# Reordering of four engine queues around projections, gating and the expert tail, with the last two expert outputs summed in PSUM

A Trainium2 kernel in raw Bass, reviewed for correctness before it was run.

## The reference

~~~python
import numpy as np
import jax
import jax.numpy as jnp
def _softmax(x, axis=-1):
    return jax.nn.softmax(x, axis=axis)
def _gelu(x):
    return jax.nn.gelu(x, approximate=True)
def _silu(x):
    return jax.nn.silu(x)
def _sigmoid(x):
    return jax.nn.sigmoid(x)
def _layernorm(x, axis=-1, eps=1e-05):
    m = jnp.mean(x, axis=axis, keepdims=True)
    v = jnp.var(x, axis=axis, keepdims=True)
    return (x - m) / jnp.sqrt(v + eps)
def _scatter_add(tgt, idx, src, axis=0):
    return tgt.at[idx].add(src)
def _segment_sum(src, seg, n):
    return jax.ops.segment_sum(src, seg, n)
kernel_name = 'mk_xattn_ffn_d1_seqx_r8_773ff0'
def setup_inputs(seed: int=0):
    np.random.seed(seed)
    _w = jnp.asarray
    def _rec_inputs():
        import jax
        import jax.numpy as jnp
        _rk = jax.random.key(seed)
        x = -0.0002928 + 1 * jax.random.normal(jax.random.fold_in(_rk, 1), (8, 128, 128), jnp.float32)
        _lenS = 128 - jax.random.randint(jax.random.fold_in(_rk, 7), (8,), 0, max(1, 128 // 4) + 1, jnp.int32)
        _lenS2 = 128 - jax.random.randint(jax.random.fold_in(_rk, 8), (8,), 0, max(1, 128 // 4) + 1, jnp.int32)
        _ctx_1024P = jax.random.normal(jax.random.fold_in(_rk, 11), (8, 16, 128), jnp.float32)
        _ctx_1024c = jax.random.dirichlet(jax.random.fold_in(_rk, 511), 0.3 * jnp.ones((16,), jnp.float32), (8, 128))
        _ctx_1024t = jnp.einsum('bsk,bkd->bsd', _ctx_1024c, _ctx_1024P)
        _ctx_1024t = _ctx_1024t * jax.lax.rsqrt(jnp.mean(jnp.square(_ctx_1024t)) + 1e-12) * 0.953939
        ctx_1024 = -1.39393e-06 + 0.999914 * (_ctx_1024t + 0.3 * jax.random.normal(jax.random.fold_in(_rk, 611), (8, 128, 128), jnp.float32))
        return (x, ctx_1024)
    x, ctx_1024 = _rec_inputs()
    def _L0_xattn_setup():
        import jax, jax.numpy as jnp
        import numpy as np
        D_MODEL = 128
        NUM_HEADS = 16
        D_K = D_MODEL // NUM_HEADS
        key = jax.random.key(seed)
        ks = jax.random.split(key, 11)
        B, S, D = (2, 256, D_MODEL)
        s = 1.0 / np.sqrt(D)
        return {'query': jax.random.normal(ks[0], (B, S, D), jnp.float32), 'key': jax.random.normal(ks[1], (B, S, D), jnp.float32), 'value': jax.random.normal(ks[2], (B, S, D), jnp.float32), 'Wq': jax.random.normal(ks[3], (D, D), jnp.float32) * s, 'bq': jnp.zeros((D,), jnp.float32), 'Wk': jax.random.normal(ks[4], (D, D), jnp.float32) * s, 'bk': jnp.zeros((D,), jnp.float32), 'Wv': jax.random.normal(ks[5], (D, D), jnp.float32) * s, 'bv': jnp.zeros((D,), jnp.float32), 'Wo': jax.random.normal(ks[6], (D, D), jnp.float32) * s, 'bo': jnp.zeros((D,), jnp.float32)}
    _L0_xattn_all = _L0_xattn_setup()
    _L0_xattn_in = {k: v for k, v in _L0_xattn_all.items() if k in ('Wq', 'bq', 'Wk', 'bk', 'Wv', 'bv', 'Wo', 'bo')}
    del _L0_xattn_all
    def _L0_ffn_setup():
        import jax, jax.numpy as jnp
        import numpy as np
        E = 8
        K = 2
        C = 128
        F = 256
        EPS = 1e-05
        key = jax.random.key(seed)
        ks = jax.random.split(key, 6)
        x = jax.random.normal(ks[0], (2, 128, C), dtype=jnp.float32)
        ln_gamma = 1.0 + 0.02 * jax.random.normal(ks[1], (C,), dtype=jnp.float32)
        ln_beta = 0.02 * jax.random.normal(ks[2], (C,), dtype=jnp.float32)
        gate_w = jax.random.normal(ks[3], (E, C), dtype=jnp.float32) / np.sqrt(C)
        w1 = jax.random.normal(ks[4], (E, F, C), dtype=jnp.float32) / np.sqrt(C)
        w2 = jax.random.normal(ks[5], (E, C, F), dtype=jnp.float32) / np.sqrt(F)
        return {'x': x, 'ln_gamma': ln_gamma, 'ln_beta': ln_beta, 'gate_w': gate_w, 'w1': w1, 'w2': w2}
    _L0_ffn_all = _L0_ffn_setup()
    _L0_ffn_in = {k: v for k, v in _L0_ffn_all.items() if k in ('ln_gamma', 'ln_beta', 'gate_w', 'w1', 'w2')}
    del _L0_ffn_all
    return {'x': x, 'ctx_1024': ctx_1024, 'L0_xattn_Wq': _L0_xattn_in['Wq'], 'L0_xattn_bq': _L0_xattn_in['bq'], 'L0_xattn_Wk': _L0_xattn_in['Wk'], 'L0_xattn_bk': _L0_xattn_in['bk'], 'L0_xattn_Wv': _L0_xattn_in['Wv'], 'L0_xattn_bv': _L0_xattn_in['bv'], 'L0_xattn_Wo': _L0_xattn_in['Wo'], 'L0_xattn_bo': _L0_xattn_in['bo'], 'L0_ffn_ln_gamma': _L0_ffn_in['ln_gamma'], 'L0_ffn_ln_beta': _L0_ffn_in['ln_beta'], 'L0_ffn_gate_w': _L0_ffn_in['gate_w'], 'L0_ffn_w1': _L0_ffn_in['w1'], 'L0_ffn_w2': _L0_ffn_in['w2']}
def reference(x, ctx_1024, L0_xattn_Wq, L0_xattn_bq, L0_xattn_Wk, L0_xattn_bk, L0_xattn_Wv, L0_xattn_bv, L0_xattn_Wo, L0_xattn_bo, L0_ffn_ln_gamma, L0_ffn_ln_beta, L0_ffn_gate_w, L0_ffn_w1, L0_ffn_w2):
    import jax
    import jax.numpy as jnp
    def _L0_xattn_ref(query, key, value, Wq, bq, Wk, bk, Wv, bv, Wo, bo):
        import jax, jax.numpy as jnp
        import numpy as np
        D_MODEL = 128
        NUM_HEADS = 16
        D_K = D_MODEL // NUM_HEADS
        B, S, D = query.shape
        H, Dk = (NUM_HEADS, D_K)
        q = (query @ Wq + bq).reshape(B, S, H, Dk).transpose(0, 2, 1, 3)
        k = (key @ Wk + bk).reshape(B, S, H, Dk).transpose(0, 2, 1, 3)
        v = (value @ Wv + bv).reshape(B, S, H, Dk).transpose(0, 2, 1, 3)
        scores = jnp.einsum('bhqd,bhkd->bhqk', q, k) / jnp.sqrt(jnp.float32(Dk))
        attn = jax.nn.softmax(scores, axis=-1)
        out = jnp.einsum('bhqk,bhkd->bhqd', attn, v)
        out = out.transpose(0, 2, 1, 3).reshape(B, S, D)
        return out @ Wo + bo
    def _L0_ffn_ref(x, ln_gamma, ln_beta, gate_w, w1, w2):
        import jax, jax.numpy as jnp
        import numpy as np
        E = 8
        K = 2
        C = 128
        F = 256
        EPS = 1e-05
        B, T, Cc = x.shape
        xf = x.reshape(-1, Cc)
        mu = jnp.mean(xf, axis=-1, keepdims=True)
        var = jnp.var(xf, axis=-1, keepdims=True)
        rn = (xf - mu) * jax.lax.rsqrt(var + EPS) * ln_gamma + ln_beta
        logits = rn @ gate_w.T
        probs = jax.nn.softmax(logits, axis=-1)
        rw, sel = jax.lax.top_k(probs, K)
        comb = jnp.sum(jax.nn.one_hot(sel, E, dtype=xf.dtype) * rw[..., None], axis=1)
        h = jax.nn.gelu(jnp.einsum('nc,efc->enf', xf, w1), approximate=False)
        y = jnp.einsum('enf,ecf->enc', h, w2)
        out = jnp.einsum('enc,ne->nc', y, comb)
        return out.reshape(B, T, Cc)
    x = x + _L0_xattn_ref(_layernorm(x, axis=-1), ctx_1024, ctx_1024, L0_xattn_Wq, L0_xattn_bq, L0_xattn_Wk, L0_xattn_bk, L0_xattn_Wv, L0_xattn_bv, L0_xattn_Wo, L0_xattn_bo)
    x = x + _L0_ffn_ref(_layernorm(x, axis=-1), L0_ffn_ln_gamma, L0_ffn_ln_beta, L0_ffn_gate_w, L0_ffn_w1, L0_ffn_w2)
    return x
_drawn_inputs = setup_inputs
def setup_inputs(seed=0):
    import zlib
    import numpy as np
    out = dict(_drawn_inputs(seed))
    spreads = {'L0_xattn_bq': (0.0, 0.1),
     'L0_xattn_bk': (0.0, 2.0),
     'L0_xattn_bv': (0.0, 0.1),
     'L0_xattn_bo': (0.0, 0.1)}
    factors = {'L0_ffn_ln_gamma': 25.774, 'L0_ffn_ln_beta': 17.638}
    for name, (base, spread) in spreads.items():
        noise = np.random.default_rng([zlib.crc32(name.encode()), seed]).standard_normal(out[name].shape)
        drawn = base * np.exp(spread * noise) if base else spread * noise
        out[name] = jnp.asarray(drawn.astype(out[name].dtype))
    for name, factor in factors.items():
        out[name] = (out[name] * factor).astype(out[name].dtype)
    return out
~~~

## The kernel before

This version passed the check below.

Parts that the change does not touch are left out, as marked.

~~~python
from contextlib import ExitStack
import concourse.bass as bass
from concourse import mybir
F32 = mybir.dt.float32
F32R = mybir.dt.float32r
BF16 = mybir.dt.bfloat16
I32 = mybir.dt.int32
ALU = mybir.AluOpType
ACT = mybir.ActivationFunctionType
AX_X = mybir.AxisListType.X
P = 128
B, S, D = 8, 128, 128
H, DK = 16, 8
G = H // 2
E, F = 8, 256
FH = F // P
EPS = 1e-5
POOL_HI, POOL_MID = 2, 4
SEGS = 6
K_SEG_PART = (0, 1, 2, 0, 1, 0)
Q_SEG_PART = (0, 0, 0, 1, 1, 2)
VW = DK + 1
WIN = 128
VCOLS = H * VW + WIN - VW
HALF = 4
CH = 2
CB = B // CH
N = CB * S
UNITS = E * CH
def build(nc, x, ctxT, pack_k, pack_v, row, w1T, w2T, ones, comb_d, out):
    with ExitStack() as ctx:
        def sb(name, shape, dt=F32):
            return ctx.enter_context(nc.sbuf_tensor(name, shape, dt))
        def sem(name):
            return ctx.enter_context(nc.semaphore(name))
# ... lines 36 to 98 left out
        ps = ctx.enter_context(nc.psum_tensor("ps", [P, 8, 512], F32))
# ... lines 100 to 166 left out
        GATE_STEPS, GATE_EXP = 14, 7
        @block.sync
        def _(sp):
            x_v = x.rearrange("b s d -> s b d")
            for h in range(2):
# ... lines 172 to 177 left out
                if h == 0:
                    sp.dma_start(pv[:, :], pack_v).then_inc(in_pv, 16)
                    sp.dma_start(rw[:, :], row.broadcast_to([P, 2 * D + E * E])).then_inc(in_rw, 16)
            sp.dma_start(w1_raw[:, :, :], w1T.rearrange("e c f -> c e f")).then_inc(w1_in, 16)
            def segments(part, res, seg_part, h, hi, rst, lo, fill, done, others=(), wants=(0, 1, 2)):
                for want in wants:
                    s_ready = (hi, rst, lo)[want]
# ... lines 185 to 220 left out
            for ch in range(CH):
# ... lines 222 to 224 left out
                for pair in range(E // 2):
# ... lines 226 to 229 left out
                    sp.dma_start(cb[:, a, :].rearrange("p e n -> p (e n)"),
                                 src.broadcast_to([P, 2 * N])).then_inc(cb_in, 16)
                    sp.wait_ge(cb_in, 16 * (n + 1))
            out_v = out.rearrange("b s d -> s b d")
            for ch in range(CH):
                sp.wait_ge(acc_done, ch + 1)
                sp.dma_start(out_v[:, CB * ch:CB * (ch + 1), :], x_all[:, CB * ch:CB * (ch + 1), :]).then_inc(out_done, 16)
            sp.wait_ge(out_done, 16 * CH)
        @block.gpsimd
        def _(pool):
            steps = [0]
            def chained(ins, t=None):
                steps[0] += 1
                ins.then_inc(pool_step, 1)
                pool.wait_ge(pool_step, steps[0])
            for i, value in enumerate((EPS, -0.5, -1.0)):
                nc.gpsimd.memset(consts[:, i, :], value).then_inc(filled_c, 1)
            pool.wait_ge(filled_c, 3)
            nc.gpsimd.memset(q_res[:, :, 0:HALF, :].bitcast(I32), 0).then_inc(filled_q, 1)
            def inv_root(w, var, count):
# ... lines 250 to 254 left out
            def root1(h):
                pool.wait_ge(mv1_done, HALF * (h + 1))
                inv_root(half1(rs1, h), mv1[:, HALF * h:HALF * (h + 1), 1], chained).then_inc(rstd1_done, 1)
            root1(0)
            nc.gpsimd.memset(v_res[:, 0:HALF, :], 1.0).then_inc(filled_v, 1)
            nc.gpsimd.memset(k_res[:, :, HALF:B, :].bitcast(I32), 0).then_inc(filled_k, 1)
            pool.wait_ge(filled_k, 2)
            for j in range(2):
                nc.gpsimd.dma_start(k_res[64 * j + 6:64 * j + 8, :, :, :], ones).then_inc(in_kones, 16)
            root1(1)
            for s, part_ready in ((POOL_HI, hi_done[1]), (POOL_MID, mid_done[1])):
                pool.wait_ge(part_ready, 1)
                nc.gpsimd.dma_start(q_res[s:P:DK, :, 0:HALF, :].rearrange("p g b n -> p g (b n)"),
                                    q_part[:, Q_SEG_PART[s], 0:HALF * S]).then_inc(stack_qp, 16)
            nc.gpsimd.memset(q_res[:, :, HALF:B, :].bitcast(I32), 0).then_inc(filled_q, 1)
            nc.gpsimd.memset(v_res[:, HALF:B, :], 1.0).then_inc(filled_v, 1)
            nc.gpsimd.memset(ones_mat[:, :], 1.0).then_inc(filled_1, 1)
            pool.wait_ge(xn_done, B)
            pool.wait_ge(in_rw, 16)
            nc.gpsimd.tensor_tensor(x_all[:, :, :], x_all[:, :, :],
                                    bo_sb.rearrange("p (o d) -> p o d", o=1).broadcast_to([P, B, D]),
                                    ALU.add).then_inc(xb_done, 1)
            nc.gpsimd.memset(y_T[:, :, :], 0.0).then_inc(filled_y, 1)
            def split(hi, lo, raw, n, done):
                nc.gpsimd.tensor_copy(hi, raw).then_inc(wh_done, 1)
                pool.wait_ge(wh_done, n)
                nc.gpsimd.tensor_tensor(lo, raw, hi, ALU.subtract).then_inc(done, 1)
            def split1(e):
                split(w1_hi[:, e, :], w1_lo[:, e, :], w1_raw[:, e, :], e + 1, w1_done)
            def split2(e):
                a = bass.ds(e, 1)
                split(w2_hi[:, a, :, :], w2_lo[:, a, :, :], w2_raw[:, a, :, :], e + (E + 1), w2_done)
            pool.wait_ge(w1_in, 16)
            for e in range(E):
                split1(e)
            pool.wait_ge(w2_in, 16)
            for e in range(E // 2):
                split2(e)
            base = steps[0]
            CHAIN2 = 3
            def root2(t, c):
                u = c % 2
                b = both(t, c)
                pool.wait_ge(mv2_done, b + 1)
                k = [0]
                def count(ins):
                    k[0] += 1
                    ins.then_inc(pool_step, 1)
                    pool.wait_ge(pool_step, b * CHAIN2 + (base + k[0]))
                count(inv_root(rs2[u], mv2[u][:, 1:2], count))
                count(nc.gpsimd.tensor_tensor(rs2[u][:, 2, :], mv2[u][:, 0:1], consts[:, 2, 0:1], ALU.mult))
                nc.gpsimd.tensor_tensor(rs2[u][:, 3, :], rs2[u][:, 2, :], rs2[u][:, 1, :], ALU.mult)\
                    .then_inc(rstd2_done, 1)
                assert k[0] == CHAIN2, k[0]
            def x_lo(t, c):
                b = both(t, c)
                pool.wait_ge(xT_sb, b + 1)
                nc.gpsimd.tensor_tensor(xf_lo[:, bass.ds(b * S, S)], xf_T[:, bass.ds(b * S, S)], xf_hi[:, bass.ds(b * S, S)],
                                        ALU.subtract).then_inc(xlo_done, 1)
            def root3(b0, b1):
                pool.wait_ge(mv3_done, b1)
                inv_root(rs3[:, :, b0:b1], mv3[:, b0:b1, 1], chained).then_inc(rstd3_done, 1)
            last = B // 2 - 1
            root2(0, 0)
            with pool.Fori(0, B // 4) as t:
                for c in range(1, 3):
                    root2(t, c)
                    split2(2 * t + (c + E // 2 - 1))
                    x_lo(t, c - 1)
            steps[0] = base + (B // 2 + 1) * CHAIN2
            root3(0, CB)
            base += 1
            root2(last, -1)
            x_lo(last, -2)
            root2(last, 0)
            x_lo(last, -1)
            root2(last, 1)
            steps[0] = base + B * CHAIN2
            x_lo(last, 0)
            root3(CB, B - 1)
            root3(B - 1, B)
            x_lo(last, 1)
            def add_up(t, u, ch):
                k = 2 * t + u
                pool.wait_ge(yw_done, k + 1)
                after(pool, yT_done, k)
                nc.gpsimd.tensor_tensor(y_T[:, ch, :], y_w[u][:, :], y_T[:, ch, :], ALU.add).then_inc(yT_done, 1)
            pool.wait_ge(filled_y, 1)
            for u in range(2):
                add_up(0, u, 0)
            for ch in range(CH):
                with pool.Fori(max(1, E // 2 * ch), E // 2 * (ch + 1)) as t:
                    for u in range(2):
                        add_up(t, u, ch)
        @block.scalar
        def _(act):
            def hi_part(n, bank, bias, part, h):
                act.wait_ge(proj_done[n], 1)
                nc.scalar.activation(part[:, 0, HALF * S * h:HALF * S * (h + 1)], ps[:, bank, :], ACT.Identity,
                                     bias=bias).then_inc(hi_done[n], 1)
            def mid_part(n, part, h):
                act.wait_ge(rest_done[n], 1)
                nc.scalar.activation(part[:, 1, HALF * S * h:HALF * S * (h + 1)], rest[:, n, :],
                                     ACT.Identity).then_inc(mid_done[n], 1)
            def xnT_copy(h):
                act.wait_ge(xnT_done, h + 1)
                nc.scalar.activation(xn_T[:, HALF * S * h:HALF * S * (h + 1)], ps[:, 1 + 4 * h, :],
                                     ACT.Identity).then_inc(xnT_sb, 1)
            act.wait_ge(filled_c, 1)
            nc.scalar.activation(warm[:, :], consts[:, 0, 0:1], ACT.Exp).then_inc(warm_done, 1)
            act.wait_ge(in_pk, 16)
            hi_part(0, 0, bk_sb, k_part, 0)
            xnT_copy(0)
            mid_part(0, k_part, 0)
            hi_part(1, 2, bq_sb, q_part, 0)
            mid_part(1, q_part, 0)
            def exps(t, c, h):
                b = both(t, c)
                act.wait_ge(t_done, 2 * b + h + 1)
# ... lines 374 to 376 left out
            def second_norm(t, c):
                b = both(t, c)
                act.wait_ge(rstd2_done, b + 1)
                nc.scalar.activation(xf[c % 2][:, :], x_all[:, b, :], ACT.Identity, scale=rs2[c % 2][:, 1, :],
                                     bias=rs2[c % 2][:, 3, :]).then_inc(xf_done, 1)
            def rows_out(t, c):
                b = both(t, c)
# ... lines 384 to 386 left out
            def oT_copy(t, c):
                b = both(t, c)
                act.wait_ge(oT_done, b + 1)
                nc.scalar.activation(o_T[c % 2][:, :], ps_oT, ACT.Identity).then_inc(oT_sb, 1)
            def x_T(t, c):
                b = both(t, c)
                act.wait_ge(xT_done, b + 1)
                nc.scalar.activation(xf_hi[:, bass.ds(b * S, S)], ps_xT, ACT.Identity).then_inc(xhi_done, 1)
                nc.scalar.activation(xf_T[:, bass.ds(b * S, S)], ps_xT, ACT.Identity).then_inc(xT_sb, 1)
            def k_copy(t, c, h):
                after(act, t_done, 2 * (both(t, c) - 2) + h + 1)
                a = slice(4 * h, 4 * h + 4)
                nc.scalar.activation(k_st[c % 2][:, a, :], k_res[:, a, both(t, c), :], ACT.Identity)\
                    .then_inc(kst_done, 1)
            def exp_gate(ch):
                a = slice(CB * ch, CB * (ch + 1))
                act.wait_ge(gate_step, GATE_STEPS * ch + GATE_EXP)
                nc.scalar.activation(pr[:, a, :], lg[:, 0, a, :], ACT.Exp).then_inc(lexp_done, 1)
            hi_part(2, 4, bk_sb, k_part, 1)
            act.wait_ge(stack_k[0], 16 * SEGS)
            act.wait_ge(in_kones, 32)
            k_copy(0, 0, 0)
            k_copy(0, 0, 1)
            xnT_copy(1)
            mid_part(2, k_part, 1)
            k_copy(0, 1, 0)
            k_copy(0, 1, 1)
            hi_part(3, 5, bq_sb, q_part, 1)
            rows_out(0, 0)
            def step(t, c, b):
                if b == B - 1:
                    exp_gate(0)
                exps(t, c, 0)
                if b + 1 < B:
                    rows_out(t, c + 1)
                if b == 0:
                    mid_part(3, q_part, 1)
                if b + 2 < B:
                    if b == 1:
                        act.wait_ge(stack_k[1], 16 * SEGS)
                    k_copy(t, c + 2, 0)
                if b >= 2:
                    second_norm(t, c - 2)
                exps(t, c, 1)
                if b >= 1:
                    oT_copy(t, c - 1)
                if b + 2 < B:
                    k_copy(t, c + 2, 1)
                if b >= 2:
                    x_T(t, c - 2)
            attention_steps(step)(act)
            last = B // 2 - 1
            nc.scalar.activation(warm[:, :], consts[:, 0, 0:1], ACT.Gelu).then_inc(warm_done, 1)
            second_norm(last, 0)
            x_T(last, 0)
            oT_copy(last, 1)
            def gelu(t, u):
                k = 2 * t + u
                act.wait_ge(f1_done, k + 1)
                after(act, hlo_done, k - 1)
                nc.scalar.activation(h_sb[u][:, :, :], ps[:, 2 * u:2 * u + 2, :], ACT.Gelu).then_inc(gelu_done, 1)
            def high(t, u):
                k = 2 * t + u
                act.wait_ge(gelu_done, k + 1)
                after(act, f2_done, k - 1)
                nc.scalar.activation(h_hi[u][:, :, :], h_sb[u][:, :, :], ACT.Copy).then_inc(hhi_done, 1)
            gelu(0, 0)
            high(0, 0)
            second_norm(last, 1)
            gelu(0, 1)
            x_T(last, 1)
            high(0, 1)
            for u in range(2):
                gelu(1, u)
                high(1, u)
            exp_gate(1)
            nc.scalar.activation(warm[:, :], consts[:, 0, 0:1], ACT.Gelu).then_inc(warm_done, 1)
            with act.Fori(2, UNITS // 2) as t:
                for u in range(2):
                    gelu(t, u)
                    high(t, u)
        @block.vector
        def _(dve):
# ... lines 470 to 473 left out
                    nc.vector.bn_stats(stats1[:, b, :], x_all[:, b, :]).then_inc(st1_done, 1)
                for b in range(HALF * h, HALF * (h + 1)):
                    dve.wait_ge(st1_done, b + 1)
                    nc.vector.bn_aggr(mv1[:, b, :], stats1[:, b, :]).then_inc(mv1_done, 1)
            def normal(h):
                dve.wait_ge(rstd1_done, h + 1)
                for b in range(HALF * h, HALF * (h + 1)):
                    nc.vector.tensor_scalar(xn[:, b, :], x_all[:, b, :], mv1[:, b, 0:1], rs1[:, 1, b:b + 1],
                                            ALU.subtract, ALU.mult).then_inc(xn_done, 1)
            def parts(n, bank, bias, part, h):
                dve.wait_ge(hi_done[n], 1)
                a = slice(HALF * S * h, HALF * S * (h + 1))
                nc.vector.scalar_tensor_tensor(out=rest[:, n, :], in0=ps[:, bank, :], scalar=bias,
                                               in1=part[:, 0, a], op0=ALU.add, op1=ALU.subtract)\
                    .then_inc(rest_done[n], 1)
                dve.wait_ge(mid_done[n], 1)
                nc.vector.tensor_tensor(part[:, 2, a], rest[:, n, :], part[:, 1, a], ALU.subtract)\
                    .then_inc(lo_done[n], 1)
            def values(h):
                dve.wait_ge(vproj_done, h + 1)
                dve.wait_ge(filled_v, h + 1)
                dve.wait_ge(in_rw, 16)
                nc.vector.tensor_tensor(
                    v_res[:, HALF * h:HALF * (h + 1), 0:H * VW].rearrange("p b (h e) -> p b h e", e=VW)[:, :, :, 0:DK],
                    ps[:, 3 + 4 * h, :].rearrange("p (b h d) -> p b h d", b=HALF, d=DK),
                    bv_sb.rearrange("p (o h d) -> p o h d", o=1, d=DK).broadcast_to([P, HALF, H, DK]),
                    ALU.add).then_inc(v_done, 1)
            def q_copy(t, c, h):
                after(dve, t_done, 2 * (both(t, c) - 2) + h + 1)
                a = slice(4 * h, 4 * h + 4)
                nc.vector.tensor_copy(q_st[c % 2][:, a, :], q_res[:, a, both(t, c), :]).then_inc(qst_done, 1)
            stats(0)
            normal(0)
            parts(0, 0, bk_sb, k_part, 0)
            stats(1)
            dve.wait_ge(in_pk, 16)
            nc.vector.tensor_copy(id_bf[:, :], id_sb).then_inc(id_ready, 1)
            parts(1, 2, bq_sb, q_part, 0)
            normal(1)
            values(0)
            parts(2, 4, bk_sb, k_part, 1)
            nc.vector.tensor_scalar(gb[:, 0, :], gate_sb, gam_sb, None, ALU.mult).then_inc(gb_done, 1)
            nc.vector.tensor_scalar(gb[:, 1, :], gate_sb, bet_sb, None, ALU.mult).then_inc(gb_done, 1)
            dve.wait_ge(stack_q[0], 16 * (SEGS - 2))
            dve.wait_ge(stack_qp, 16 * 2)
            for c in range(2):
                for h in range(2):
                    q_copy(0, c, h)
            def maxima(t, c, h, banks=ps_s):
                b = both(t, c)
                dve.wait_ge(s_done, 2 * b + h + 1)
                after(dve, nm_done, b - 1)
                nc.vector.tensor_reduce(mx[c % 2][:, :, 4 * h:4 * h + 4], banks, AX_X, ALU.max)\
                    .then_inc(max_done, 1)
            def minus(t, c):
                b = both(t, c)
                u = c % 2
                dve.wait_ge(max_done, 2 * b + 2)
                after(dve, nmT_done, b - 1)
                nc.vector.tensor_scalar(nm[u][:, :, 0, :], mx[u][:, :, :], -1.0, None, ALU.mult).then_inc(nmh_done, 1)
                dve.wait_ge(nmh_done, b + 1)
                nc.vector.scalar_tensor_tensor(out=nm[u][:, :, 1, :], in0=mx[u][:, :, :], scalar=-1.0,
                                               in1=nm[u][:, :, 0, :], op0=ALU.mult, op1=ALU.subtract)\
                    .then_inc(nm_done, 1)
            def norm(t, c):
# ... lines 539 to 541 left out
                after(dve, on_done, b)
                nc.vector.reciprocal(rden[:, :, :], acc[:, :, :, DK]).then_inc(rden_done, 1)
                dve.wait_ge(rden_done, b + 1)
                nc.vector.tensor_tensor(
# ... lines 546 to 548 left out
            def residual(t, c):
# ... lines 550 to 552 left out
                if c < 2 and isinstance(t, int):
                    dve.wait_ge(xb_done, 1)
                nc.vector.tensor_tensor(x_all[:, b, :], ps_op, x_all[:, b, :], ALU.add).then_inc(x1_done, 1)
            def stats_x1(t, c):
                b = both(t, c)
# ... lines 558 to 573 left out
            steps = [0]
            def chained(ins):
                steps[0] += 1
                ins.then_inc(gate_step, 1)
                dve.wait_ge(gate_step, steps[0])
            def over_e(a):
                return a.rearrange("p (b o) -> p b o", o=1).broadcast_to([P, CB, E])
            def over_b(a):
                return a.rearrange("p (o e) -> p o e", o=1).broadcast_to([P, CB, E])
            def gate_logits(ch):
                a = slice(CB * ch, CB * (ch + 1))
                dve.wait_ge(mv3_done, CB * (ch + 1))
                dve.wait_ge(lg_mm, ch + 1)
                chained(nc.vector.tensor_tensor(lg[:, 1, a, :], mv3[:, a, 0:1].broadcast_to([P, CB, E]),
                                                over_b(ps_gs[:, 0:E]), ALU.mult))
                chained(nc.vector.tensor_tensor(lg[:, 2, a, :], ps_lg.rearrange("p (b e) -> p b e", e=E)[:, a, :],
                                                lg[:, 1, a, :], ALU.subtract))
                dve.wait_ge(rstd3_done, 1 + 2 * ch)
                chained(nc.vector.tensor_tensor(lg[:, 1, a, :], lg[:, 2, a, :], over_e(rs3[:, 1, a]), ALU.mult))
                chained(nc.vector.tensor_tensor(lg[:, 2, a, :], lg[:, 1, a, :], over_b(ps_gs[:, E:2 * E]), ALU.add))
                chained(nc.vector.tensor_reduce(lmax[:, a], lg[:, 2, a, :], AX_X, ALU.max))
                chained(nc.vector.tensor_tensor(lg[:, 3, a, :], lg[:, 2, a, :], over_e(lmax[:, a]), ALU.subtract))
                chained(nc.vector.tensor_copy(lg[:, 0, a, :], lg[:, 3, a, :]))
                assert steps[0] == GATE_STEPS * ch + GATE_EXP
            def gate_weights(ch):
                a = slice(CB * ch, CB * (ch + 1))
                dve.wait_ge(lexp_done, ch + 1)
                chained(nc.vector.tensor_reduce(lsum[:, a], pr[:, a, :], AX_X, ALU.add))
                chained(nc.vector.reciprocal(lrec[:, a], lsum[:, a]))
                chained(nc.vector.tensor_tensor(lg[:, 1, a, :], pr[:, a, :], over_e(lrec[:, a]), ALU.mult))
                prob_e = lg[:, 1, a, :]
                mine = prob_e.rearrange("p b (e o) -> p b e o", o=1).broadcast_to([P, CB, E, E])
                their = prob_e.rearrange("p b (o e) -> p b o e", o=1).broadcast_to([P, CB, E, E])
                nc.vector.tensor_tensor(rk[:, 0, a, :, :], their, mine, ALU.is_gt).then_inc(gate_step, 1)
                steps[0] += 1
                chained(nc.vector.tensor_tensor(rk[:, 1, a, :, :], their, mine, ALU.is_equal))
                low_b = low_sb.rearrange("p (o n) -> p o n", o=1).broadcast_to([P, CB, E * E])
                eq = rk[:, 1, a, :, :].rearrange("p b a c -> p b (a c)")
                gt = rk[:, 0, a, :, :].rearrange("p b a c -> p b (a c)")
                chained(nc.vector.tensor_tensor(eq, eq, low_b, ALU.mult))
                chained(nc.vector.tensor_tensor(gt, gt, eq, ALU.add))
                nc.vector.tensor_reduce(rank[:, a, :], rk[:, 0, a, :, :], AX_X, ALU.add).then_inc(rank_done, 1)
                dve.wait_ge(rank_done, ch + 1)
                nc.vector.scalar_tensor_tensor(out=comb[:, ch, :, :].rearrange("p e b -> p b e"),
                                               in0=rank[:, a, :], scalar=1.5,
                                               in1=lg[:, 1, a, :],
                                               op0=ALU.is_lt, op1=ALU.mult).then_inc(comb_done, 1)
                assert steps[0] == GATE_STEPS * (ch + 1)
            def comb_out_copy(ch):
                dve.wait_ge(cT_done, ch + 1)
                nc.vector.tensor_copy(comb_T[ch][:, :], ps_cT).then_inc(cT_sb, 1)
            maxima(0, 0, 0)
            maxima(0, 0, 1, ps_t)
            minus(0, 0)
            maxima(0, 1, 0)
            maxima(0, 1, 1)
            minus(0, 1)
            parts(3, 5, bq_sb, q_part, 1)
            values(1)
            def step(t, c, b):
                if b == B - 2:
                    aggregate(0, CB)
                if b == B - 1:
                    gate_logits(0)
                if b + 2 < B:
                    if b == 1:
                        dve.wait_ge(stack_q[1], 16 * SEGS)
                    q_copy(t, c + 2, 0)
                if b >= 1:
                    norm(t, c - 1)
                if b == B - 1:
                    gate_weights(0)
                if b + 2 < B:
                    q_copy(t, c + 2, 1)
                    maxima(t, c + 2, 0)
                if b >= 1:
                    residual(t, c - 1)
                if b + 2 < B:
                    maxima(t, c + 2, 1)
                    minus(t, c + 2)
                if b >= 1:
                    stats_x1(t, c - 1)
                if b >= 2:
                    stats_xf(t, c - 2)
            attention_steps(step)(dve)
            last = B // 2 - 1
            comb_out_copy(0)
            norm(last, 1)
            stats_xf(last, 0)
            aggregate(CB, B - 1)
            residual(last, 1)
            stats_x1(last, 1)
            def low(t, u):
                k = 2 * t + u
                dve.wait_ge(hhi_done, k + 1)
                after(dve, f2_done, k - 1)
                nc.vector.tensor_tensor(h_lo[u][:, :, :], h_sb[u][:, :, :], h_hi[u][:, :, :], ALU.subtract)\
                    .then_inc(hlo_done, 1)
            def weigh(t, u, ch):
                k = 2 * t + u
                if u == 0:
                    dve.wait_ge(cb_in, 16 * t + 16)
                dve.wait_ge(f2_done, k + 1)
                after(dve, yT_done, k - 1)
                nc.vector.tensor_tensor(y_w[u][:, :], ps[:, 4 + u, :],
                                        cb[:, bass.ds(k - E * ch, 1), :].rearrange("p e n -> p (e n)"), ALU.mult)\
                    .then_inc(yw_done, 1)
            def add_out(ch):
                dve.wait_ge(y_done, ch + 1)
                a = slice(CB * ch, CB * (ch + 1))
                nc.vector.tensor_tensor(x_all[:, a, :], ps_y.rearrange("p (b d) -> p b d", d=D), x_all[:, a, :],
                                        ALU.add).then_inc(acc_done, 1)
            low(0, 0)
            stats_xf(last, 1)
            aggregate(B - 1, B)
            low(0, 1)
            gate_logits(1)
            low(1, 0)
            weigh(0, 0, 0)
            low(1, 1)
            weigh(0, 1, 0)
            low(2, 0)
            weigh(1, 0, 0)
            gate_weights(1)
            low(2, 1)
            weigh(1, 1, 0)
            comb_out_copy(1)
            low(3, 0)
            weigh(2, 0, 0)
            low(3, 1)
            weigh(2, 1, 0)
            low(4, 0)
            weigh(3, 0, 0)
            low(4, 1)
            weigh(3, 1, 0)
            low(5, 0)
            weigh(4, 0, 1)
            low(5, 1)
            weigh(4, 1, 1)
            add_out(0)
            with dve.Fori(6, UNITS // 2) as t:
                for u in range(2):
                    low(t, u)
                    weigh(t - 1, u, 1)
            for u in range(2):
                weigh(UNITS // 2 - 1, u, 1)
            add_out(1)
        @block.tensor
        def _(pe):
            def proj(n, bank, w, src, h):
                nc.tensor.matmul(ps[:, bank, :], w, src[:, HALF * S * h:HALF * S * (h + 1)],
                                 start=True, stop=True).then_inc(proj_done[n], 1)
            def turn(h):
                for b in range(HALF * h, HALF * (h + 1)):
                    pe.wait_ge(xn_done, b + 1)
                    i = b % HALF
                    last = nc.tensor.transpose(ps[:, 1 + 4 * h, 128 * i:128 * i + 128], xn[:, b, :], id_sb)
                last.then_inc(xnT_done, 1)
            def vproj(h):
                for b in range(HALF * h, HALF * (h + 1)):
                    i = b % HALF
                    last = nc.tensor.matmul(ps[:, 3 + 4 * h, 128 * i:128 * i + 128], ctx_T[:, S * b:S * b + S],
                                            wv_sb, start=True, stop=True)
                last.then_inc(vproj_done, 1)
            pe.wait_ge(in_pk, 16)
            pe.wait_ge(in_ctx[0], 16)
            proj(0, 0, wk_sb, ctx_T, 0)
            turn(0)
            pe.wait_ge(in_pv, 16)
            vproj(0)
            pe.wait_ge(xnT_sb, 1)
            proj(1, 2, wq_sb, xn_T, 0)
            pe.wait_ge(in_ctx[1], 16)
            proj(2, 4, wk_sb, ctx_T, 1)
            vproj(1)
            turn(1)
            pe.wait_ge(xnT_sb, 2)
            proj(3, 5, wq_sb, xn_T, 1)
            def rows64(j):
                return slice(64 * j, 64 * j + 64)
            def scores(t, c, h, banks=ps_s):
                b = both(t, c)
# ... lines 756 to 760 left out
                for i in range(4):
                    for j in range(2):
                        last = nc.tensor.matmul(banks[:, j, i, :], q_st[u][rows64(j), 4 * h + i, :],
                                                k_st[u][rows64(j), 4 * h + i, :], start=True, stop=True)
                last.then_inc(s_done, 1)
# ... lines 766 to 794 left out
            def out_T(t, c):
                b = both(t, c)
                pe.wait_ge(on_done, b + 1)
                after(pe, x1_done, b)
                nc.tensor.transpose(ps_oT, o_n[c % 2][:, :], id_sb).then_inc(oT_done, 1)
            def out_proj(t, c):
                pe.wait_ge(oT_sb, both(t, c) + 1)
                nc.tensor.matmul(ps_op, o_T[c % 2][:, :], wo_sb, start=True, stop=True).then_inc(op_done, 1)
            def turn_x(t, c, ahead):
                pe.wait_ge(xf_done, both(t, c) + 1)
                pe.wait_ge(x1_done, both(t, c) + ahead)
                nc.tensor.transpose(ps_xT, xf[c % 2][:, :], id_sb).then_inc(xT_done, 1)
            def gate_products(b0, b1):
                if b0 == 0:
                    pe.wait_ge(nmT_sb, B)
# ... lines 810 to 812 left out
                for b in range(b0, b1):
                    pe.wait_ge(xT_sb, b + 1)
                    last = nc.tensor.matmul(ps_lg[:, E * b:E * b + E], xf_T[:, S * b:S * b + S], gb[:, 0, :],
                                            start=True, stop=True)
                return last
            def comb_turn(ch):
                pe.wait_ge(comb_done, ch + 1)
                nc.tensor.transpose(ps_cT, comb[:, ch, :, :].rearrange("p e b -> p (e b)"), id_sb)\
                    .then_inc(cT_done, 1)
# ... lines 822 to 828 left out
            def step(t, c, b):
# ... lines 830 to 844 left out
                if b == B - 2:
                    gate_products(0, CB).then_inc(lg_mm, 1)
                products(t, c, 0, 4, between)
                if b == B - 1:
# ... lines 849 to 852 left out
            def first(k):
                ch, e = divmod(k, E)
                pe.wait_ge(w1_done, e + 1)
                after(pe, gelu_done, k - 1)
                a = slice(N * ch, N * (ch + 1))
                for fh in range(FH):
                    w = slice(P * fh, P * fh + P)
                    for i, (l, r) in enumerate(((w1_lo, xf_hi), (w1_hi, xf_lo), (w1_hi, xf_hi))):
                        last = nc.tensor.matmul(ps[:, 2 * (k % 2) + fh, :], l[:, e, w], r[:, a],
                                                start=(i == 0), stop=(i == 2))
                last.then_inc(f1_done, 1)
            def second(k):
                ch, e = divmod(k, E)
                u = k % 2
                pe.wait_ge(w2_done, e + 1)
                pe.wait_ge(hlo_done, k + 1)
                after(pe, yw_done, k - 1)
                for fh in range(FH):
                    for i, (l, r) in enumerate(((w2_hi, h_hi), (w2_lo, h_hi), (w2_hi, h_lo))):
                        last = nc.tensor.matmul(ps[:, 4 + u, :], l[:, e, fh, :], r[u][:, fh, :],
                                                start=(fh == 0 and i == 0), stop=(fh == FH - 1 and i == 2))
                last.then_inc(f2_done, 1)
            def out_turn(ch):
                pe.wait_ge(yT_done, E * (ch + 1))
                after(pe, acc_done, ch)
                for i in range(CB):
                    last = nc.tensor.transpose(ps_y[:, D * i:D * i + D], y_T[:, ch, S * i:S * i + S], id_sb)
                last.then_inc(y_done, 1)
            last = B // 2 - 1
            products(last, 1, 1)
            turn_x(last, 0, 1)
            pe.wait_ge(max_done, 2 * B)
            pe.wait_ge(xlo_done, CB)
            first(0)
            pe.wait_ge(xT_sb, B - 1)
            out_T(last, 1)
            pe.wait_ge(cT_sb, 1)
            gate_products(CB, B - 1)
            out_proj(last, 1)
            first(1)
            first(2)
            turn_x(last, 1, 1)
            gate_products(B - 1, B).then_inc(lg_mm, 1)
            pe.wait_ge(on_done, B)
            pe.wait_ge(xT_sb, B)
            for k in range(UNITS):
                second(k)
                if k == 4:
                    comb_turn(1)
                if k + 3 == E:
                    pe.wait_ge(xlo_done, B)
                if k + 3 < UNITS:
                    first(k + 3)
                if k == E + 1:
                    out_turn(0)
            out_turn(1)
def kernel(**inputs):
    import ml_dtypes
    import numpy as np
    import concourse.bacc as bacc
    from concourse.bass_utils import run_bass_kernel_spmd as run
    a = {k: np.asarray(v) for k, v in inputs.items()}
    head_major = lambda w: w.reshape(w.shape[0], G, 2, DK).transpose(0, 2, 3, 1).reshape(w.shape[0], D)
# ... lines 916 to 931 left out
    args = {k: nc.dram_tensor(f"in_{k}", v.shape, mybir.dt.from_np(v.dtype), kind="ExternalInput").ap()
            for k, v in arrays.items()}
    comb_d = nc.dram_tensor("comb_T_dram", (CH, CB * E, S), F32, kind="Internal").ap()
    out = nc.dram_tensor("out", (B, S, D), F32, kind="ExternalOutput").ap()
# ... lines 936 to 939 left out
~~~

## The change

The change shortens the critical path of the fused cross-attention and mixture-of-experts kernel by moving ready work ahead of work that would stall each in-order queue. Query staging, gate logits, gate weights (now in three stages), `split2`, `x_T` and the late `turn_x` are all moved. On VectorE, `weigh` now goes ahead of `low`. The last two weighted expert outputs skip the GpSimd sum: `out_turn` turns them with identity matmuls that accumulate onto the turned `y_T`.

~~~diff
--- before.py
+++ after.py
@@ -317,10 +317,10 @@
             last = B // 2 - 1
             root2(0, 0)
             with pool.Fori(0, B // 4) as t:
                 for c in range(1, 3):
+                    split2(2 * t + (c + E // 2 - 1))
                     root2(t, c)
-                    split2(2 * t + (c + E // 2 - 1))
                     x_lo(t, c - 1)
             steps[0] = base + (B // 2 + 1) * CHAIN2
             root3(0, CB)
             base += 1
@@ -341,10 +341,10 @@
                 nc.gpsimd.tensor_tensor(y_T[:, ch, :], y_w[u][:, :], y_T[:, ch, :], ALU.add).then_inc(yT_done, 1)
             pool.wait_ge(filled_y, 1)
             for u in range(2):
                 add_up(0, u, 0)
-            for ch in range(CH):
-                with pool.Fori(max(1, E // 2 * ch), E // 2 * (ch + 1)) as t:
+            for t0, t1, ch in ((1, E // 2, 0), (E // 2, UNITS // 2 - 1, 1)):
+                with pool.Fori(t0, t1) as t:
                     for u in range(2):
                         add_up(t, u, ch)
         @block.scalar
         def _(act):
@@ -413,11 +413,11 @@
             k_copy(0, 1, 1)
             hi_part(3, 5, bq_sb, q_part, 1)
             rows_out(0, 0)
             def step(t, c, b):
+                exps(t, c, 0)
                 if b == B - 1:
                     exp_gate(0)
-                exps(t, c, 0)
                 if b + 1 < B:
                     rows_out(t, c + 1)
                 if b == 0:
                     mid_part(3, q_part, 1)
@@ -437,9 +437,8 @@
             attention_steps(step)(act)
             last = B // 2 - 1
             nc.scalar.activation(warm[:, :], consts[:, 0, 0:1], ACT.Gelu).then_inc(warm_done, 1)
             second_norm(last, 0)
-            x_T(last, 0)
             oT_copy(last, 1)
             def gelu(t, u):
                 k = 2 * t + u
                 act.wait_ge(f1_done, k + 1)
@@ -450,8 +449,9 @@
                 act.wait_ge(gelu_done, k + 1)
                 after(act, f2_done, k - 1)
                 nc.scalar.activation(h_hi[u][:, :, :], h_sb[u][:, :, :], ACT.Copy).then_inc(hhi_done, 1)
             gelu(0, 0)
+            x_T(last, 0)
             high(0, 0)
             second_norm(last, 1)
             gelu(0, 1)
             x_T(last, 1)
@@ -479,15 +479,17 @@
                 dve.wait_ge(rstd1_done, h + 1)
                 for b in range(HALF * h, HALF * (h + 1)):
                     nc.vector.tensor_scalar(xn[:, b, :], x_all[:, b, :], mv1[:, b, 0:1], rs1[:, 1, b:b + 1],
                                             ALU.subtract, ALU.mult).then_inc(xn_done, 1)
-            def parts(n, bank, bias, part, h):
+            def second_part(n, bank, bias, part, h):
                 dve.wait_ge(hi_done[n], 1)
                 a = slice(HALF * S * h, HALF * S * (h + 1))
                 nc.vector.scalar_tensor_tensor(out=rest[:, n, :], in0=ps[:, bank, :], scalar=bias,
                                                in1=part[:, 0, a], op0=ALU.add, op1=ALU.subtract)\
                     .then_inc(rest_done[n], 1)
+            def third_part(n, part, h):
                 dve.wait_ge(mid_done[n], 1)
+                a = slice(HALF * S * h, HALF * S * (h + 1))
                 nc.vector.tensor_tensor(part[:, 2, a], rest[:, n, :], part[:, 1, a], ALU.subtract)\
                     .then_inc(lo_done[n], 1)
             def values(h):
                 dve.wait_ge(vproj_done, h + 1)
@@ -503,23 +505,27 @@
                 a = slice(4 * h, 4 * h + 4)
                 nc.vector.tensor_copy(q_st[c % 2][:, a, :], q_res[:, a, both(t, c), :]).then_inc(qst_done, 1)
             stats(0)
             normal(0)
-            parts(0, 0, bk_sb, k_part, 0)
+            second_part(0, 0, bk_sb, k_part, 0)
+            third_part(0, k_part, 0)
             stats(1)
             dve.wait_ge(in_pk, 16)
             nc.vector.tensor_copy(id_bf[:, :], id_sb).then_inc(id_ready, 1)
-            parts(1, 2, bq_sb, q_part, 0)
+            second_part(1, 2, bq_sb, q_part, 0)
+            third_part(1, q_part, 0)
             normal(1)
             values(0)
-            parts(2, 4, bk_sb, k_part, 1)
+            second_part(2, 4, bk_sb, k_part, 1)
+            dve.wait_ge(stack_q[0], 16 * (SEGS - 2))
+            dve.wait_ge(stack_qp, 16 * 2)
+            q_copy(0, 0, 0)
+            q_copy(0, 0, 1)
+            third_part(2, k_part, 1)
+            q_copy(0, 1, 0)
+            q_copy(0, 1, 1)
             nc.vector.tensor_scalar(gb[:, 0, :], gate_sb, gam_sb, None, ALU.mult).then_inc(gb_done, 1)
             nc.vector.tensor_scalar(gb[:, 1, :], gate_sb, bet_sb, None, ALU.mult).then_inc(gb_done, 1)
-            dve.wait_ge(stack_q[0], 16 * (SEGS - 2))
-            dve.wait_ge(stack_qp, 16 * 2)
-            for c in range(2):
-                for h in range(2):
-                    q_copy(0, c, h)
             def maxima(t, c, h, banks=ps_s):
                 b = both(t, c)
                 dve.wait_ge(s_done, 2 * b + h + 1)
                 after(dve, nm_done, b - 1)
@@ -594,32 +600,34 @@
                 chained(nc.vector.tensor_reduce(lmax[:, a], lg[:, 2, a, :], AX_X, ALU.max))
                 chained(nc.vector.tensor_tensor(lg[:, 3, a, :], lg[:, 2, a, :], over_e(lmax[:, a]), ALU.subtract))
                 chained(nc.vector.tensor_copy(lg[:, 0, a, :], lg[:, 3, a, :]))
                 assert steps[0] == GATE_STEPS * ch + GATE_EXP
-            def gate_weights(ch):
+            def gate_weights(ch, stage):
                 a = slice(CB * ch, CB * (ch + 1))
-                dve.wait_ge(lexp_done, ch + 1)
-                chained(nc.vector.tensor_reduce(lsum[:, a], pr[:, a, :], AX_X, ALU.add))
-                chained(nc.vector.reciprocal(lrec[:, a], lsum[:, a]))
-                chained(nc.vector.tensor_tensor(lg[:, 1, a, :], pr[:, a, :], over_e(lrec[:, a]), ALU.mult))
                 prob_e = lg[:, 1, a, :]
-                mine = prob_e.rearrange("p b (e o) -> p b e o", o=1).broadcast_to([P, CB, E, E])
-                their = prob_e.rearrange("p b (o e) -> p b o e", o=1).broadcast_to([P, CB, E, E])
-                nc.vector.tensor_tensor(rk[:, 0, a, :, :], their, mine, ALU.is_gt).then_inc(gate_step, 1)
-                steps[0] += 1
-                chained(nc.vector.tensor_tensor(rk[:, 1, a, :, :], their, mine, ALU.is_equal))
-                low_b = low_sb.rearrange("p (o n) -> p o n", o=1).broadcast_to([P, CB, E * E])
                 eq = rk[:, 1, a, :, :].rearrange("p b a c -> p b (a c)")
                 gt = rk[:, 0, a, :, :].rearrange("p b a c -> p b (a c)")
-                chained(nc.vector.tensor_tensor(eq, eq, low_b, ALU.mult))
-                chained(nc.vector.tensor_tensor(gt, gt, eq, ALU.add))
-                nc.vector.tensor_reduce(rank[:, a, :], rk[:, 0, a, :, :], AX_X, ALU.add).then_inc(rank_done, 1)
-                dve.wait_ge(rank_done, ch + 1)
-                nc.vector.scalar_tensor_tensor(out=comb[:, ch, :, :].rearrange("p e b -> p b e"),
-                                               in0=rank[:, a, :], scalar=1.5,
-                                               in1=lg[:, 1, a, :],
-                                               op0=ALU.is_lt, op1=ALU.mult).then_inc(comb_done, 1)
-                assert steps[0] == GATE_STEPS * (ch + 1)
+                if stage == 0:
+                    dve.wait_ge(lexp_done, ch + 1)
+                    chained(nc.vector.tensor_reduce(lsum[:, a], pr[:, a, :], AX_X, ALU.add))
+                    chained(nc.vector.reciprocal(lrec[:, a], lsum[:, a]))
+                    chained(nc.vector.tensor_tensor(prob_e, pr[:, a, :], over_e(lrec[:, a]), ALU.mult))
+                if stage == 1:
+                    mine = prob_e.rearrange("p b (e o) -> p b e o", o=1).broadcast_to([P, CB, E, E])
+                    their = prob_e.rearrange("p b (o e) -> p b o e", o=1).broadcast_to([P, CB, E, E])
+                    nc.vector.tensor_tensor(rk[:, 0, a, :, :], their, mine, ALU.is_gt).then_inc(gate_step, 1)
+                    steps[0] += 1
+                    chained(nc.vector.tensor_tensor(rk[:, 1, a, :, :], their, mine, ALU.is_equal))
+                    low_b = low_sb.rearrange("p (o n) -> p o n", o=1).broadcast_to([P, CB, E * E])
+                    chained(nc.vector.tensor_tensor(eq, eq, low_b, ALU.mult))
+                if stage == 2:
+                    chained(nc.vector.tensor_tensor(gt, gt, eq, ALU.add))
+                    nc.vector.tensor_reduce(rank[:, a, :], rk[:, 0, a, :, :], AX_X, ALU.add).then_inc(rank_done, 1)
+                    dve.wait_ge(rank_done, ch + 1)
+                    nc.vector.scalar_tensor_tensor(out=comb[:, ch, :, :].rearrange("p e b -> p b e"),
+                                                   in0=rank[:, a, :], scalar=1.5, in1=prob_e,
+                                                   op0=ALU.is_lt, op1=ALU.mult).then_inc(comb_done, 1)
+                    assert steps[0] == GATE_STEPS * (ch + 1)
             def comb_out_copy(ch):
                 dve.wait_ge(cT_done, ch + 1)
                 nc.vector.tensor_copy(comb_T[ch][:, :], ps_cT).then_inc(cT_sb, 1)
             maxima(0, 0, 0)
@@ -627,28 +635,30 @@
             minus(0, 0)
             maxima(0, 1, 0)
             maxima(0, 1, 1)
             minus(0, 1)
-            parts(3, 5, bq_sb, q_part, 1)
+            second_part(3, 5, bq_sb, q_part, 1)
+            third_part(3, q_part, 1)
             values(1)
             def step(t, c, b):
                 if b == B - 2:
                     aggregate(0, CB)
-                if b == B - 1:
-                    gate_logits(0)
                 if b + 2 < B:
                     if b == 1:
                         dve.wait_ge(stack_q[1], 16 * SEGS)
                     q_copy(t, c + 2, 0)
                 if b >= 1:
                     norm(t, c - 1)
                 if b == B - 1:
-                    gate_weights(0)
+                    for stage in range(3):
+                        gate_weights(0, stage)
                 if b + 2 < B:
                     q_copy(t, c + 2, 1)
                     maxima(t, c + 2, 0)
                 if b >= 1:
                     residual(t, c - 1)
+                if b == B - 2:
+                    gate_logits(0)
                 if b + 2 < B:
                     maxima(t, c + 2, 1)
                     minus(t, c + 2)
                 if b >= 1:
@@ -687,35 +697,20 @@
             stats_xf(last, 1)
             aggregate(B - 1, B)
             low(0, 1)
             gate_logits(1)
-            low(1, 0)
-            weigh(0, 0, 0)
-            low(1, 1)
-            weigh(0, 1, 0)
-            low(2, 0)
-            weigh(1, 0, 0)
-            gate_weights(1)
-            low(2, 1)
-            weigh(1, 1, 0)
-            comb_out_copy(1)
-            low(3, 0)
-            weigh(2, 0, 0)
-            low(3, 1)
-            weigh(2, 1, 0)
-            low(4, 0)
-            weigh(3, 0, 0)
-            low(4, 1)
-            weigh(3, 1, 0)
-            low(5, 0)
-            weigh(4, 0, 1)
-            low(5, 1)
-            weigh(4, 1, 1)
+            for k in range(2, 12):
+                weigh(k // 2 - 1, k % 2, (k - 2) // E)
+                low(k // 2, k % 2)
+                if k in (5, 6, 7):
+                    gate_weights(1, k - 5)
+                if k == 8:
+                    comb_out_copy(1)
             add_out(0)
             with dve.Fori(6, UNITS // 2) as t:
                 for u in range(2):
+                    weigh(t - 1, u, 1)
                     low(t, u)
-                    weigh(t - 1, u, 1)
             for u in range(2):
                 weigh(UNITS // 2 - 1, u, 1)
             add_out(1)
         @block.tensor
@@ -738,12 +733,12 @@
             pe.wait_ge(in_pk, 16)
             pe.wait_ge(in_ctx[0], 16)
             proj(0, 0, wk_sb, ctx_T, 0)
             turn(0)
+            pe.wait_ge(xnT_sb, 1)
+            proj(1, 2, wq_sb, xn_T, 0)
             pe.wait_ge(in_pv, 16)
             vproj(0)
-            pe.wait_ge(xnT_sb, 1)
-            proj(1, 2, wq_sb, xn_T, 0)
             pe.wait_ge(in_ctx[1], 16)
             proj(2, 4, wk_sb, ctx_T, 1)
             vproj(1)
             turn(1)
@@ -872,33 +867,39 @@
                         last = nc.tensor.matmul(ps[:, 4 + u, :], l[:, e, fh, :], r[u][:, fh, :],
                                                 start=(fh == 0 and i == 0), stop=(fh == FH - 1 and i == 2))
                 last.then_inc(f2_done, 1)
             def out_turn(ch):
-                pe.wait_ge(yT_done, E * (ch + 1))
+                pe.wait_ge(yT_done, min(E * (ch + 1), UNITS - 2))
                 after(pe, acc_done, ch)
+                parts = [y_T[:, ch, :]]
+                if ch == CH - 1:
+                    pe.wait_ge(yw_done, UNITS)
+                    parts += [y_w[0], y_w[1]]
                 for i in range(CB):
-                    last = nc.tensor.transpose(ps_y[:, D * i:D * i + D], y_T[:, ch, S * i:S * i + S], id_sb)
+                    for n, part in enumerate(parts):
+                        last = nc.tensor.matmul(ps_y[:, D * i:D * i + D], part[:, S * i:S * i + S], id_sb,
+                                                start=(n == 0), stop=(n == len(parts) - 1))
                 last.then_inc(y_done, 1)
             last = B // 2 - 1
             products(last, 1, 1)
-            turn_x(last, 0, 1)
             pe.wait_ge(max_done, 2 * B)
             pe.wait_ge(xlo_done, CB)
             first(0)
-            pe.wait_ge(xT_sb, B - 1)
             out_T(last, 1)
             pe.wait_ge(cT_sb, 1)
-            gate_products(CB, B - 1)
+            gate_products(CB, B - 2)
             out_proj(last, 1)
             first(1)
+            turn_x(last, 0, 2)
             first(2)
+            pe.wait_ge(xT_sb, B - 1)
             turn_x(last, 1, 1)
-            gate_products(B - 1, B).then_inc(lg_mm, 1)
             pe.wait_ge(on_done, B)
-            pe.wait_ge(xT_sb, B)
             for k in range(UNITS):
                 second(k)
-                if k == 4:
+                if k == 0:
+                    gate_products(B - 2, B).then_inc(lg_mm, 1)
+                if k == 5:
                     comb_turn(1)
                 if k + 3 == E:
                     pe.wait_ge(xlo_done, B)
                 if k + 3 < UNITS:
~~~

## The check

The check is the build for the chip, then a run in the instruction-level simulator with its race detector on. The run must end, and the outputs must be finite and agree with the reference within bounds. The ways it can end:

A. it passes
B. a data race: two accesses to the same memory (SBUF, PSUM or DRAM) that nothing orders, a PSUM bank conflict among them
C. a semaphore race: a wait that different increments can meet, or an increment or clear that is not ordered with a wait and can change what the wait sees
D. deadlock or hang: instructions wait on each other for ever, whether the build finds the cycle, the simulator stops, or the run times out
E. NaN or inf turns up in an output or on the way
F. wrong values: finite, but they differ from the reference by more than the check allows
G. a read of memory that was never written or still holds another tile's data, or an access out of bounds
H. the build refuses the kernel: no space, an operand or instruction that the hardware rules do not allow, or a check of the builder such as low-precision accumulation
I. the chip stops the program with an error

## The review, before the run

**PSUM bank of `ps_oT`, `ps_op`, `ps_xT` (least trusted).** `out_T` waits on `x1_done`, and so does `turn_x`. The old tail also put `pe.wait_ge(xT_sb, B-1)` before `out_T(last, 1)`. Together these suggest one shared bank.
- `turn_x(last, 0, 2)` now follows `out_proj(last, 1)`. It waits `x1_done >= 8`, so the residual of batch 7 has read `ps_op`. `gate_products(CB, B - 2)` has already waited `xT_sb >= 6`.
- `turn_x(last, 1, 1)` follows `pe.wait_ge(xT_sb, B - 1)`. This is sound.
- `out_T(last, 1)` now runs before any wait that covers `x_T` of batch 5. It waits only `on_done >= 8` and `x1_done >= 7`. In time, `products(last, 1, 1)`, `first(0)` and the `norm` of batch 7 lie between, far longer than two 128-column copies. No visible semaphore states the order, so a strict bank-level detector could object.

**`second(0)` without `xT_sb >= B`.** It writes bank 4, while `x_T(last, 1)` may still be waiting behind `gelu(0, 1)`. `second(1)` writes bank 5, after `gate_products(B - 2, B)` has waited `xT_sb >= 8`. This is safe if `ps_xT` is not in bank 4. The accumulator probably holds bank 4: it is free early, and `on_done` still guards `second(0)`. The layout is not shown.

**Sum of the last units.**
- `add_up` covers k = 0, 1, then 2–7 and 8–13, so `yT_done` ends at 14.
- `out_turn(0)` waits 8. `out_turn(1)` waits min(16, 14) = 14 and `yw_done >= 16`.
- `weigh` of unit 15 waits `yT_done >= 14`, which is reached. Nothing overwrites `y_w` afterwards.
- Each 128-column group runs start, middle, stop before the next group's start. The Trainium skill's "PSUM — Partial Sum Buffer" page says start clears the bits of the whole bank but not the data, so finished groups survive.
- `y_T.T @ id_sb` keeps the layout of the transpose it replaces.

**Gate of half 0.**
- `gate_logits(0)` in step 6 needs `lg_mm` (PE step 6), `mv3_done >= 4` (`aggregate` at the start of step 6) and `rstd3_done >= 1`. Pool reaches `root3(0, CB)` after `root2` of batch 4, which needs `stats_x1` from step 5 only.
- `exp_gate(0)` now follows `exps` of batch 7. Those scores need nothing that VectorE issues after `gate_weights(0)`, because `residual` of batch 6 itself needs `oT_copy`, which follows `exps` of batch 7. There is no cycle.

**Counts in `gate_weights`.** Seven logit steps plus stages of 3, 3 and 1 give 14, as the assert demands. The un-waited `is_gt` is covered by the next `chained` wait.

**Expert tail.**
- `weigh(k-2)` before `low(k)` needs `second(k-2)`, whose `low(k-2)` is earlier in the queue.
- `comb_turn(1)` after `second(5)` waits for stage 2, after `low` of unit 7. That needs `first(7)` (issued at PE k = 4) and `f2_done >= 6` (from `second(5)`). Both precede the turn.
- `comb_out_copy(1)` at k = 8 precedes unit 8's `weigh` at k = 10. The channel index `(k - 2) // E` is right.
- `add_out(0)` waits for `out_turn(0)`, which needs only units 0–7 summed.

**Scalar tail.** `gelu(0, 0)` needs only `first(0)`. `x_T(last, 0)` then needs `turn_x`, which depends on `oT_copy`, earlier on ScalarE. No cycle.

**Query staging.** The wait on `stack_q[0]` now precedes `third_part(2)`. This would hang only if SP waits on `lo_done[2]` before finishing query half 0. The hidden SP code probably stacks that half first. Bank 4 is still released through `rest_done[2]` and `mid_part(2)`.

**Other moves.** `split2` still covers 4 to 7 and its `wh_done` targets do not change. `proj(1)` before `vproj(0)` uses different banks. Arithmetic changes only in `out_turn`: identity matmuls replace the transposes, and the last two weighted expert outputs are added in PSUM.

A 54%, B 33%, C 2%, D 6%, E 1%, F 2%, G 1%, H 1%, I 0%.

Forecast: A

## The result

The version failed with a data race.

~~~text
PsumBankConflict: PSUM bank conflict (core 0): PE WRITE(ps) and the earlier Activation READ(ps) both use PSUM bank 7, partitions 0-31, and nothing orders them: the earlier instruction is Activation instruction #77 and engine PE is only synchronized with Activation instructions through #75. Two engines may not access one 2048-byte PSUM bank within the same 32-partition quadrant at the same time, reads included and whether or not their bytes overlap (here partitions 0-127 on Activation and 0-127 on PE): the bank is one single-ported RAM per partition and the hardware does not arbitrate. On trn2 the NEFF runs to completion and NRT reports TRAINIUM_NC_ERROR_TYPE_PSUM_COLLISION (NRT_EXEC_COMPLETED_WITH_ERR, code 1004), a colliding read can return corrupted data and a colliding Activation or DVE write is mostly dropped; measured for every pairing of a PE write, an Activation read or write and a DVE read or write in one block, clean across quadrants and across banks. Order the two with a semaphore wait, or put them on different banks. (neuron-cc's scheduler fences such pairs, in a pass concourse does not run; Tile serializes the accesses to each PSUM bank.)
Prior Instruction I-707 : ACT Activation out=[dt.float32@xf_T_set+640:[[1024, 128], [1, 128]]] in=[dt.float32@ps_set+3968:[[4096, 128], [1, 128]], 0, 1, 0] func=ActivationFunctionType.Identity  update:S[xT_sb]++1
Current Instruction I-1863 :  PE Matmult wait:S[x1_done]>=7 out=[dt.float32@ps_set+3584:[[4096, 128], [1, 128]]] in=[dt.float32@pk_set+256:[[396, 128], [1, 128]], dt.float32@o_n1_set:[[128, 128], [1, 128]]] start_tensor_calc=True stop_tensor_calc=True is_transpose=True tile_size=(128, 128) tile_position=(0, 0)  update:S[oT_done]++1
~~~

## The repair

A later version passed the same check. Against the failing version:

~~~diff
--- before.py
+++ after.py
@@ -878,18 +878,19 @@
                     for n, part in enumerate(parts):
                         last = nc.tensor.matmul(ps_y[:, D * i:D * i + D], part[:, S * i:S * i + S], id_sb,
                                                 start=(n == 0), stop=(n == len(parts) - 1))
                 last.then_inc(y_done, 1)
             last = B // 2 - 1
             products(last, 1, 1)
             pe.wait_ge(max_done, 2 * B)
             pe.wait_ge(xlo_done, CB)
             first(0)
+            pe.wait_ge(xT_sb, B - 2)
             out_T(last, 1)
             pe.wait_ge(cT_sb, 1)
             gate_products(CB, B - 2)
             out_proj(last, 1)
             first(1)
             turn_x(last, 0, 2)
             first(2)
             pe.wait_ge(xT_sb, B - 1)
             turn_x(last, 1, 1)
~~~

## Why

**What the message names.** The earlier access reads `ps_set+3968`, which is 7·512 + 384, so it is bank 7 from column 384. It writes `xf_T_set+640`, which is 5·128, and increments `xT_sb`. That is the second copy of `x_T` for batch 5, so `ps_xT` lies in bank 7. The later access is a transpose of `o_n1` into 3584 = 7·512 with `S[x1_done]>=7`. That is `out_T(last, 1)` for batch 7, writing `ps_oT` at the start of the same bank. The columns are disjoint, but both use all 128 partitions, so every quadrant is shared.

**How the order was lost.** The old tail had `pe.wait_ge(xT_sb, B - 1)` directly before `out_T(last, 1)`. The value 7 covered the `x_T` copies of batches 0 to 6. `turn_x(last, 0, 1)`, also ahead of `out_T`, waited for `xf_done` of 7 as well, which `second_norm(last, 0)` sets after the copies of batch 5 in ScalarE's queue. The change moved `turn_x(last, 0, ...)` to after `first(1)`, and moved this wait to after `first(2)`. The wait could not simply have stayed in place with its old count. An `xT_sb` of 7 needs `turn_x` of batch 6, which now stands behind `out_T` in the same PE queue, so PE would have waited for itself. Batch 5, whose turn still comes in the loop, needed a wait of its own and got none.

**What PE knows at `out_T(last, 1)`.**
- `xlo_done >= 4` covers `x_T` only up to batch 3, because `x_lo` waits for `xT_sb` one batch at a time.
- `x1_done >= 7` means `residual` of batch 6 is done. That needs `out_proj` of batch 6, which waits for `oT_copy` of batch 6.
- `on_done >= 8` goes through `norm` of batch 7; no visible wait on that path reaches a later ScalarE instruction.
- The next wait that reaches the copy is in `gate_products(CB, B - 2)`, where b = 5 gives `xT_sb >= 6`. It comes after `out_T`.

In ScalarE's step for b = 7 the order is `oT_copy(t, c - 1)`, then the two copies of `x_T(t, c - 2)`. PE is therefore behind the instruction just before `x_T` of batch 5, and behind neither copy. This fits the tool's "only synchronized with Activation instructions through #75" and #77 as the unordered reader.

**The repair.** The added `pe.wait_ge(xT_sb, B - 2)` waits for 6. `x_T` increments `xT_sb` once per batch and ScalarE runs in order, so 6 means the copies of batches 0 to 5 are done. `turn_x` of batch 5 is already issued in the loop; the failing run reached that copy before `out_T`. The wait can therefore be met. It states the missing order with a real semaphore, so it cures the race. It is the only functional line that differs, and the repaired version passes.

**What the repair leaves alone.** The later `turn_x`, the move of `gate_products` into the `second` loop, the PSUM sum in `out_turn`, the split of `parts` and `gate_weights`, and the swaps on Pool, ScalarE and VectorE all remain in the passing version.

**Not settled.** The tool reports missing order, not that the two accesses met in time. The PE loop body is partly left out, so how late `turn_x` of batch 5 runs, and how much margin existed, cannot be read here.

## On a chip

It could do harm: the Trainium skill's page "PSUM — Partial Sum Buffer" and the tool's own text say that a PE write and a ScalarE read of one bank and quadrant at once raise `PSUM_COLLISION` (status 1004), and that the colliding read can return wrong data. Here that read could put wrong values into `xf_T` for batch 5, which `gate_products` uses. Whether the two would overlap in time on the chip is not shown; the code merely leaves it unenforced.

## The review in hindsight

The review named the fault but chose another letter. Under its least trusted place it inferred the shared bank. It saw that `out_T(last, 1)` "now runs before any wait that covers `x_T` of batch 5", counted `x1_done >= 7`, and wrote that "No visible semaphore states the order".

The step that went wrong is "In time, `products(last, 1, 1)`, `first(0)` and the `norm` of batch 7 lie between, far longer than two 128-column copies." It let an estimate of duration stand in for order, although the check runs with a race detector. It then put B at 33% against 54% for A.

The printed waits, with the shared bank that the review had inferred, pointed to the race, although the bank layout and the waits of `norm` are left out. `x1_done >= 7` leads back to `oT_copy` of batch 6, and in ScalarE's `step` for b = 7, where the `k_copy` branch is skipped, the next call is `x_T(t, c - 2)`. PE's knowledge thus stops one call short of the reader. In the old tail two visible waits ahead of `out_T` reached past it: the one directly before it and the `xf_done` wait in `turn_x(last, 0, 1)`. The change put both behind `out_T`.

Its other closures, such as the counts of `yT_done` and the gate stages, are consistent with the repaired version passing unchanged. Its doubt about `second(0)` also closes: the message puts `ps_xT` in bank 7, not bank 4.

## What to carry to other kernels

When a wait, or a call that contains one, moves along an engine's queue, list every instruction it used to guard, and check that each still has a wait ahead of it. If the old count can no longer be met at the old place, a smaller count may still be needed there. For PSUM, follow the semaphores back to the last instruction of the other engine that is known to be done, and treat any later access to the same bank and quadrant as unordered unless it in turn waits for this one, even at disjoint columns. Intervening work that looks long enough is not an order.
